# A change to a kernel

A Trainium2 kernel in raw Bass. Each change is traced through the code before it is run; then its result is given, and at the end why.

## The reference

~~~python
import numpy as np
import jax
import jax.numpy as jnp
def _softmax(x, axis=-1):
    return jax.nn.softmax(x, axis=axis)
def _gelu(x):
    return jax.nn.gelu(x, approximate=True)
def _silu(x):
    return jax.nn.silu(x)
def _sigmoid(x):
    return jax.nn.sigmoid(x)
def _layernorm(x, axis=-1, eps=1e-05):
    m = jnp.mean(x, axis=axis, keepdims=True)
    v = jnp.var(x, axis=axis, keepdims=True)
    return (x - m) / jnp.sqrt(v + eps)
def _scatter_add(tgt, idx, src, axis=0):
    return tgt.at[idx].add(src)
def _segment_sum(src, seg, n):
    return jax.ops.segment_sum(src, seg, n)
kernel_name = 'mk_seq_postln_d1_jaxref_r8_549e9b'
def setup_inputs(seed: int=0):
    np.random.seed(seed)
    _w = jnp.asarray
    def _L0_attn_setup():
        import jax, jax.numpy as jnp
        import numpy as np
        HEAD_NUM = 16
        NEG_BIG = 1000000.0
        key = jax.random.key(seed)
        ks = jax.random.split(key, 5)
        E = 128
        B, S = (1, 512)
        x = jax.random.normal(ks[0], (B, S, E), dtype=jnp.float32)
        W1 = jax.random.normal(ks[1], (E, 3 * E), dtype=jnp.float32) * (1.0 / np.sqrt(E))
        b1 = jax.random.normal(ks[2], (3 * E,), dtype=jnp.float32) * 0.02
        Wp = jax.random.normal(ks[3], (E, E), dtype=jnp.float32) * (1.0 / np.sqrt(E))
        bp = jax.random.normal(ks[4], (E,), dtype=jnp.float32) * 0.02
        return {'x': x, 'W1': W1, 'b1': b1, 'Wp': Wp, 'bp': bp}
    _L0_attn_in = _L0_attn_setup()
    def _L0_ffn_setup():
        import jax, jax.numpy as jnp
        import numpy as np
        DIM = 128
        def _reference_tuple_inner(x, W_r, W_k, W_v, mu_r, mu_k):
            B, T, C = x.shape
            x_prev = jnp.concatenate([jnp.zeros((B, 1, C), x.dtype), x[:, :-1, :]], axis=1)
            xr = mu_r * x + (1.0 - mu_r) * x_prev
            xk = mu_k * x + (1.0 - mu_k) * x_prev
            r = jax.nn.sigmoid(jnp.einsum('btc,dc->btd', xr, W_r))
            k = jnp.einsum('btc,dc->btd', xk, W_k)
            k_act = jnp.square(jax.nn.relu(k))
            out = r * jnp.einsum('btc,dc->btd', k_act, W_v)
            new_state = x[:, -1, :]
            return (out, new_state)
        key = jax.random.key(seed)
        ks = jax.random.split(key, 6)
        B, T, C = (8, 256, DIM)
        x = jax.random.normal(ks[0], (B, T, C), dtype=jnp.float32)
        s = 1.0 / np.sqrt(C)
        W_r = jax.random.uniform(ks[1], (C, C), jnp.float32, -s, s)
        W_k = jax.random.uniform(ks[2], (C, C), jnp.float32, -s, s)
        W_v = jax.random.uniform(ks[3], (C, C), jnp.float32, -s, s)
        mu_r = jax.random.uniform(ks[4], (C,), jnp.float32)
        mu_k = jax.random.uniform(ks[5], (C,), jnp.float32)
        return {'x': x, 'W_r': W_r, 'W_k': W_k, 'W_v': W_v, 'mu_r': mu_r, 'mu_k': mu_k}
    _L0_ffn_in = _L0_ffn_setup()
    _d = {'L0_attn_x': _L0_attn_in['x'], 'L0_attn_W1': _L0_attn_in['W1'], 'L0_attn_b1': _L0_attn_in['b1'], 'L0_attn_Wp': _L0_attn_in['Wp'], 'L0_attn_bp': _L0_attn_in['bp'], 'L0_ffn_W_r': _L0_ffn_in['W_r'], 'L0_ffn_W_k': _L0_ffn_in['W_k'], 'L0_ffn_W_v': _L0_ffn_in['W_v'], 'L0_ffn_mu_r': _L0_ffn_in['mu_r'], 'L0_ffn_mu_k': _L0_ffn_in['mu_k']}
    _x0 = _d['L0_attn_x']
    _d['L0_attn_x'] = jax.random.normal(jax.random.fold_in(jax.random.key(seed), 1), (16, 512, 128), dtype=_x0.dtype)
    del _x0
    return _d
def reference(L0_attn_x, L0_attn_W1, L0_attn_b1, L0_attn_Wp, L0_attn_bp, L0_ffn_W_r, L0_ffn_W_k, L0_ffn_W_v, L0_ffn_mu_r, L0_ffn_mu_k):
    def _L0_attn_ref(x, W1, b1, Wp, bp):
        import jax, jax.numpy as jnp
        import numpy as np
        HEAD_NUM = 16
        NEG_BIG = 1000000.0
        B, S, E = x.shape
        H = HEAD_NUM
        d = E // H
        dk = jnp.asarray(d, x.dtype) ** 0.5
        h = x @ W1 + b1
        h = jnp.swapaxes(h.reshape(B, S, H, 3 * d), 1, 2)
        q, k, v = (h[..., :d], h[..., d:2 * d], h[..., 2 * d:])
        w = jnp.einsum('bhqd,bhkd->bhqk', q, k) / dk
        mask = jnp.tril(jnp.ones((S, S), dtype=x.dtype))
        w = jax.nn.softmax(w * mask - (1.0 - mask) * NEG_BIG, axis=-1)
        a = jnp.einsum('bhqk,bhkd->bhqd', w, v)
        a = jnp.swapaxes(a, 1, 2).reshape(B, S, E)
        return a @ Wp + bp
    def _L0_ffn_ref(x, W_r, W_k, W_v, mu_r, mu_k):
        import jax, jax.numpy as jnp
        import numpy as np
        DIM = 128
        def _reference_tuple_inner(x, W_r, W_k, W_v, mu_r, mu_k):
            B, T, C = x.shape
            x_prev = jnp.concatenate([jnp.zeros((B, 1, C), x.dtype), x[:, :-1, :]], axis=1)
            xr = mu_r * x + (1.0 - mu_r) * x_prev
            xk = mu_k * x + (1.0 - mu_k) * x_prev
            r = jax.nn.sigmoid(jnp.einsum('btc,dc->btd', xr, W_r))
            k = jnp.einsum('btc,dc->btd', xk, W_k)
            k_act = jnp.square(jax.nn.relu(k))
            out = r * jnp.einsum('btc,dc->btd', k_act, W_v)
            new_state = x[:, -1, :]
            return (out, new_state)
        return _reference_tuple_inner(x, W_r, W_k, W_v, mu_r, mu_k)[0]
    x = L0_attn_x
    x = _layernorm(x + _L0_attn_ref(x, L0_attn_W1, L0_attn_b1, L0_attn_Wp, L0_attn_bp), axis=-1)
    x = _layernorm(x + _L0_ffn_ref(x, L0_ffn_W_r, L0_ffn_W_k, L0_ffn_W_v, L0_ffn_mu_r, L0_ffn_mu_k), axis=-1)
    return x
_drawn_inputs = setup_inputs
def setup_inputs(seed=0):
    import zlib
    import numpy as np
    out = dict(_drawn_inputs(seed))
    spreads = {}
    factors = {'L0_attn_b1': 3.065, 'L0_attn_bp': 2.784, 'L0_ffn_W_r': 3.182, 'L0_ffn_mu_r': 6.298}
    for name, (base, spread) in spreads.items():
        noise = np.random.default_rng([zlib.crc32(name.encode()), seed]).standard_normal(out[name].shape)
        drawn = base * np.exp(spread * noise) if base else spread * noise
        out[name] = jnp.asarray(drawn.astype(out[name].dtype))
    for name, factor in factors.items():
        out[name] = (out[name] * factor).astype(out[name].dtype)
    return out
~~~

## The kernel

This version passes the check below.

~~~python
from contextlib import ExitStack
import concourse.bass as bass
from concourse import mybir
F32 = mybir.dt.float32
BF16 = mybir.dt.bfloat16
ACT = mybir.ActivationFunctionType
ALU = mybir.AluOpType
AX_X = mybir.AxisListType.X
P = 128
BATCH, SEQ, E = 16, 512, 128
HEADS, DH = 16, 8
PAIRS = HEADS // 2
BLK = 128
HROWS = 64
QBLK = 64
NQBLK = SEQ // QBLK
TT = SEQ // P
CHUNKS = 5
GROUPS = 2 * CHUNKS
BANKS = 3
QUARTET = 4
TERMS = 6 * DH
MROWS = 2
LEADING = 3 * DH
MAXIMA = QUARTET * NQBLK
PARTS = 3
LOADED = 16 * 2 * 2 * 4
EPS = 1e-5
MASKED = -1e30
SCALE = DH ** -0.5
C_IDENT, C_DUP, C_MASK, C_END = 0, 128, 256, 320
OFFSET = {"X": 3, "A": 2, "S": 1, "T": 0, "D": -1, "E": -2}
FIRST_STEP, LAST_STEP = -3, 17
SPARE_USES = {
    ("X", "xT"): (6, 1),
    ("A", "q"): (0, 1), ("A", "k"): (1, 1),
    ("S", "v"): (5, 1), ("S", "max0"): (6, 0),
    ("T", "max1"): (1, 0), ("T", "sums0"): (8, 1),
    ("D", "sums1"): (2, 1), ("D", "attnT"): (3, 1), ("D", "project"): (5, 0), ("D", "hT"): (8, 0),
    ("E", "key"): (2, 0), ("E", "gate"): (3, 0), ("E", "value"): (4, 1),
}
LATE = ("T", "D", "E")
LEAD = 0
def bank(n):
    return n % BANKS
def bank_free(n):
    return n - BANKS + 1
def active(stage, b):
    return 0 <= b + OFFSET[stage] < BATCH
def before(stage, b):
    return min(max(b + OFFSET[stage], 0), BATCH)
def late(b, g):
    t = GROUPS * b + g + LEAD
    return t // GROUPS, t % GROUPS
def spare_bank(use, n):
    return 0
def spare_order():
    order = {}
    for b in range(FIRST_STEP, LAST_STEP + 1):
        for g in range(GROUPS):
            for place in range(2):
                due = [(stage, use, frame) for (stage, use), at in SPARE_USES.items()
                       for frame, fg in [late(b, g) if stage in LATE else (b, g)]
                       if at == (fg, place) and active(stage, frame)]
                assert len(due) <= 1, due
                order[b, g, place] = [(stage, use, before(stage, frame)) for stage, use, frame in due]
    return order
ORDER = spare_order()
def shifted(b, g, by):
    at = GROUPS * b + g + by
    return at // GROUPS, at % GROUPS, 0
def spare_counts():
    counts, used = {}, {}
    for uses in ORDER.values():
        for _, use, n in uses:
            k = spare_bank(use, n)
            counts[use, n] = used.get(k, 0)
            used[k] = counts[use, n] + 1
    return counts
COUNTS = spare_counts()
def exp_chunk(c, i):
    if c == CHUNKS - 1:
        return [(i - i % 2 + j, i % 2, 2, SEQ // 2 * j, SEQ // 2) for j in range(2)]
    head = (c // 2 + i) % 2
    if c % 2 == 0:
        return [(i, head, 0, 0, SEQ)]
    return [(i, head, 1, 0, SEQ - BLK), (i, head, 3, SEQ - BLK, BLK)]
def max_chunk(c):
    wide = SEQ - QBLK * c
    if c in (0, CHUNKS - 1):
        return [(NQBLK - 1 - c, 0, wide)]
    return [(NQBLK - 1 - c, 0, wide), (c - 1, wide, SEQ - wide)]
def half_of(i, hh):
    return hh ^ (i % 2)
def block_program(nc, x, W1, b1, Wp, bp, Wr, Wk, Wv, mu_r, mu_k, consts, out):
    with ExitStack() as ctx:
        def sb(name, shape, dt=F32):
            return ctx.enter_context(nc.sbuf_tensor(name, shape, dt))
        def ps(name, shape):
            return ctx.enter_context(nc.psum_tensor(name, shape, F32))
        def sem(name):
            return ctx.enter_context(nc.semaphore(name))
        cst = sb("cst", [P, C_END])
        ident = cst[:, C_IDENT:C_IDENT + P]
        dup = sb("dup", [P, P], BF16)
        qmask = sb("qmask", [P, 2, QBLK], BF16)
        w1 = sb("w1", [E, 3 * E])
        w1p = sb("w1p", [E, 3, E])
        wff = sb("wff", [E, 3, E])
        wffT = sb("wffT", [E, 3, E])
        wp = sb("wp", [E, E])
        rows = sb("rows", [1, 4 * E])
        rowsp = sb("rowsp", [1, 3, E])
        ones = sb("ones", [1, P])
        bias = sb("bias", [P, 2 * E])
        vcol = sb("vcol", [E, 1])
        mus = sb("mus", [P, 2])
        half_power = sb("half_power", [P, TT])
        xa = sb("xa", [P, TT, E])
        xT = sb("xT", [P, 2, SEQ])
        qk_rest = sb("qk_rest", [P, 2, SEQ])
        qk_parts = sb("qk_parts", [P, 2 * PARTS, SEQ], BF16)
        qop = sb("qop", [P, 2, PAIRS, SEQ], BF16)
        kop = sb("kop", [P, 2, PAIRS, SEQ], BF16)
        vop = sb("vop", [P, 2, TT, PAIRS, 2, 4 * DH])
        rowmax = sb("rowmax", [P, 2, PAIRS, NQBLK])
        negmax = sb("negmax", [MAXIMA, P])
        negmax_parts = sb("negmax_parts", [MAXIMA, MROWS, P], BF16)
        probs = sb("probs", [P, 2, QUARTET, SEQ])
        osum = sb("osum", [P, 2, SEQ])
        inv = sb("inv", [P, 2, TT, QUARTET, 2])
        attn = sb("attn", [P, TT, HEADS, DH])
        attnT = sb("attnT", [E, SEQ])
        xres = sb("xres", [P, TT, E])
        xbias = sb("xbias", [P, TT, E])
        y = sb("y", [P, TT, E])
        stats = sb("stats", [P, 2, TT, 6])
        moments = sb("moments", [P, 2, TT, 2])
        vareps = sb("vareps", [P, 2, TT])
        rstd = sb("rstd", [P, 2, TT])
        h = sb("h", [P, 2, TT, E])
        hT = sb("hT", [P, SEQ + 1])
        step_d = sb("step_d", [P, SEQ])
        scaled = sb("scaled", [P, 2, SEQ])
        mixed = sb("mixed", [P, 2, SEQ])
        krelu = sb("krelu", [P, SEQ])
        ksq = sb("ksq", [P, SEQ])
        gate = sb("gate", [P, SEQ])
        gated = sb("gated", [P, SEQ])
        z = sb("z", [P, TT, E])
        result = sb("result", [P, TT, E])
        tps = ps("tps", [P, BANKS, SEQ])
        sps = ps("sps", [P, BANKS, SEQ])
        ops = ps("ops", [P, SEQ])
        spare = ps("spare", [P, SEQ])
        d_parts = nc.dram_tensor("d_parts", (2, 2, 2, PAIRS, DH, PARTS, SEQ), BF16, kind="Internal").ap()
        d_max = nc.dram_tensor("d_max", (2, MROWS, 2, MAXIMA, QBLK), BF16, kind="Internal").ap()
        weights_in = sem("weights_in")
        kop_cleared = sem("kop_cleared")
        vop_cleared = sem("vop_cleared")
        setup_pe = sem("setup_pe")
        setup_act = sem("setup_act")
        setup_dve = sem("setup_dve")
        armed = sem("armed")
        xa_in = sem("xa_in")
        xres_in = sem("xres_in")
        spare_written = [sem("spare_written")]
        spare_read = [sem("spare_read")]
        qk_split = sem("qk_split")
        qk_high = sem("qk_high")
        qk_middle = sem("qk_middle")
        parts_out = sem("parts_out")
        ops_in = [sem("ops_in0"), sem("ops_in1")]
        s_done = sem("s_done")
        s_reduced = sem("s_reduced")
        max_high = sem("max_high")
        max_split = sem("max_split")
        max_out = sem("max_out")
        max_in = [sem("max_in0"), sem("max_in1")]
        t_done = sem("t_done")
        exp_done = sem("exp_done")
        masked = sem("masked")
        pv_done = sem("pv_done")
        o_copied = sem("o_copied")
        inv_done = sem("inv_done")
        xbias_done = sem("xbias_done")
        stats_done = sem("stats_done")
        moments_done = sem("moments_done")
        vareps_done = sem("vareps_done")
        rstd_done = sem("rstd_done")
        h_done = sem("h_done")
        step_done = sem("step_done")
        scaled_done = sem("scaled_done")
        mixed_done = sem("mixed_done")
        ksq_done = sem("ksq_done")
        z_done = sem("z_done")
        stats2_done = sem("stats2_done")
        moments2_done = sem("moments2_done")
        vareps2_done = sem("vareps2_done")
        rstd2_done = sem("rstd2_done")
        result_done = sem("result_done")
        stored = sem("stored")
        def wait(eng, semaphore, value):
            if value > 0:
                eng.wait_ge(semaphore, value)
        def is_written(eng, use, n, taken=None):
            if 0 <= n < BATCH and spare_bank(use, n) != taken:
                eng.wait_ge(spare_written[spare_bank(use, n)], COUNTS[use, n] + 1)
        def is_read(eng, use, n, taken=None):
            if 0 <= n < BATCH and spare_bank(use, n) != taken:
                eng.wait_ge(spare_read[spare_bank(use, n)], COUNTS[use, n] + 1)
        def part(i, t):
            return qk_parts[:, t if i == 0 else 2 * PARTS - 1 - t, :]
        spares = [spare]
        def run_steps(step):
            for b in range(FIRST_STEP, LAST_STEP + 1):
                step(b)
        block = ctx.enter_context(nc.Block())
        @block.sync
        def _(sp):
            for dst, src in (
                (cst[:], consts),
                (w1[:], W1),
                (wp[:], Wp),
                (wff[:, 0, :], Wr), (wff[:, 1, :], Wk), (wff[:, 2, :], Wv),
                (rows[:, 0:3 * E], b1.rearrange("(o n) -> o n", o=1)),
                (rows[:, 3 * E:], bp.rearrange("(o n) -> o n", o=1)),
                (mus[:, 0:1], mu_r.rearrange("(n o) -> n o", o=1)),
                (mus[:, 1:2], mu_k.rearrange("(n o) -> n o", o=1)),
            ):
                sp.dma_start(dst, src).then_inc(weights_in, 16)
            def load_operands(par, half):
                prs = slice(QUARTET * half, QUARTET * half + QUARTET)
                for hh in range(2):
                    r = HROWS * hh
                    for qk_i, operand, order in ((0, qop, (0, 0, 1)), (1, kop, (2, 1, 2))):
                        src = d_parts[par, qk_i, hh, prs]
                        for i, part in enumerate(order):
                            sp.dma_start(operand[r + DH * i:r + DH * i + DH, par, prs, :],
                                         src[:, :, part, :].rearrange("p d n -> d p n")).then_inc(ops_in[half], 16)
                        sp.dma_start(operand[r + LEADING:r + TERMS, par, prs, :],
                                     src.rearrange("p d t n -> (d t) p n")).then_inc(ops_in[half], 16)
            def load_max(par, half, count):
                wait(sp, max_split, count + 1)
                sp.dma_start(d_max[half].rearrange("i h r q -> r i h q"),
                             negmax_parts[:].rearrange("r i (h q) -> r i h q", h=2)).then_inc(max_out, 16)
                wait(sp, max_out, 16 * (count + 1))
                for hh in range(2):
                    r = HROWS * hh + TERMS
                    for odd in range(2):
                        sp.dma_start(qop[r:r + MROWS, par, QUARTET * half + odd:QUARTET * half + QUARTET:2, :],
                                     d_max[half, :, half_of(odd, hh)].rearrange(
                                         "i (p o a) q -> o i p (a q)", o=2, a=NQBLK)[odd])\
                            .then_inc(max_in[half], 16)
            def step(b):
                par, other = b % 2, 1 - b % 2
                if active("S", b):
                    wait(sp, parts_out, 16 * before("A", b))
                    wait(sp, t_done, 4 * GROUPS * before("T", b))
                    wait(sp, s_done, 4 * GROUPS * before("S", b))
                    load_operands(other, 1)
                if active("T", b):
                    load_max(par, 1, 2 * before("T", b) + 1)
                if active("X", b):
                    is_written(sp, "xT", before("X", b) - 1)
                    sp.dma_start(xa[:], x[b + OFFSET["X"]].rearrange("(t p) e -> p t e", p=P)).then_inc(xa_in, 16)
                if active("D", b):
                    wait(sp, xbias_done, before("D", b))
                    sp.dma_start(xres[:], x[b + OFFSET["D"]].rearrange("(t p) e -> p t e", p=P)).then_inc(xres_in, 16)
                if active("A", b):
                    wait(sp, qk_split, 2 * (before("A", b) + 1))
                    wait(sp, ops_in[0], LOADED * before("A", b))
                    wait(sp, ops_in[1], LOADED * before("S", b))
                    sp.dma_start(d_parts[par].rearrange("k h p d t n -> (h p d) k t n"),
                                 qk_parts[:].rearrange("r (k t) n -> r k t n", k=2)).then_inc(parts_out, 16)
                if active("A", b):
                    wait(sp, parts_out, 16 * (before("A", b) + 1))
                    if before("A", b) == 0:
                        sp.wait_ge(kop_cleared, 1)
                    if active("T", b):
                        wait(sp, t_done, 4 * GROUPS * before("T", b) + 4 * CHUNKS)
                    if active("S", b):
                        wait(sp, s_done, 4 * GROUPS * before("S", b) + 2 * GROUPS)
                    load_operands(par, 0)
                if active("S", b):
                    load_max(other, 0, 2 * before("S", b))
                if active("E", b):
                    wait(sp, result_done, before("E", b) + 1)
                    sp.dma_start(out[b + OFFSET["E"]].rearrange("(t p) e -> p t e", p=P), result[:]).then_inc(stored, 16)
            run_steps(step)
            sp.wait_ge(stored, 16 * BATCH)
        @block.tensor
        def _(pe):
            pe.wait_ge(weights_in, 16 * 10)
            for i in range(3):
                last = nc.tensor.transpose(spare[:, E * i:E * i + E], wff[:, i, :], ident)
            last.then_inc(setup_pe, 1)
            pe.wait_ge(setup_act, 1)
            pe.wait_ge(setup_dve, 1)
            for i in range(3):
                last = nc.tensor.matmul(spare[:, i:i + 1], rowsp[:, i, :], ones[:, 0:1], start=True, stop=True)
            last.then_inc(setup_pe, 1)
            pe.wait_ge(setup_act, 2)
            nc.tensor.matmul(spare[:, E:2 * E], ones[:], rows[:, 3 * E:], start=True, stop=False)
            nc.tensor.matmul(spare[:, E:2 * E], vcol[:].to_broadcast([E, P]), wp[:], start=False, stop=True)\
                .then_inc(setup_pe, 1)
            pe.wait_ge(armed, 1)
            def rowmax_transpose(spare, par, half):
                src = rowmax[:, par, QUARTET * half:QUARTET * half + QUARTET, :].rearrange("p a b -> p (a b)")
                return nc.tensor.transpose(spare[0:MAXIMA, 0:P], src, ident)
            def tokens_by_weights(spare, tokensT, weights):
                for t in range(TT):
                    last = nc.tensor.matmul(spare[:, P * t:P * t + P], tokensT[:, P * t:P * t + P], weights,
                                            start=True, stop=True)
                return last
            def spare_use(use, n):
                k, par = spare_bank(use, n), n % 2
                spare = spares[k]
                wait(pe, spare_read[k], COUNTS[use, n])
                if use == "xT":
                    wait(pe, xa_in, 16 * (n + 1))
                    for t in range(TT):
                        last = nc.tensor.transpose(spare[:, P * t:P * t + P], xa[:, t, :], ident)
                elif use in ("q", "k"):
                    is_read(pe, "xT", n, k)
                    last = nc.tensor.matmul(spare[:], w1p[:, "qk".index(use), :], xT[:, par], start=True, stop=True)
                elif use == "v":
                    is_read(pe, "xT", n, k)
                    last = tokens_by_weights(spare, xT[:, par], w1p[:, 2, :])
                elif use == "max0":
                    wait(pe, s_reduced, 4 * GROUPS * n + 2 * GROUPS)
                    last = rowmax_transpose(spare, par, 0)
                elif use == "max1":
                    wait(pe, s_reduced, 4 * GROUPS * (n + 1))
                    last = rowmax_transpose(spare, par, 1)
                elif use in ("sums0", "sums1"):
                    half = int(use[-1])
                    wait(pe, o_copied, 2 * n + half + 1)
                    for t in range(TT):
                        last = nc.tensor.transpose(spare[:, P * t:P * t + P], osum[:, half, P * t:P * t + P], ident)
                elif use == "attnT":
                    is_read(pe, "sums0", n, k)
                    is_read(pe, "sums1", n, k)
                    for t in range(TT):
                        last = nc.tensor.transpose(spare[:, P * t:P * t + P],
                                                   attn[:, t].rearrange("q h d -> q (h d)"), ident)
                elif use == "project":
                    is_read(pe, "attnT", n, k)
                    last = tokens_by_weights(spare, attnT, wp[:])
                elif use == "hT":
                    wait(pe, h_done, n + 1)
                    for t in range(TT):
                        last = nc.tensor.transpose(spare[:, P * t:P * t + P], h[:, par, t, :], ident)
                elif use == "key":
                    wait(pe, mixed_done, 2 * n + 2)
                    last = nc.tensor.matmul(spare[:], wffT[:, 1, :], mixed[:, 1, :], start=True, stop=True)
                elif use == "gate":
                    last = tokens_by_weights(spare, mixed[:, 0, :], wffT[:, 0, :])
                elif use == "value":
                    wait(pe, ksq_done, n + 1)
                    last = tokens_by_weights(spare, ksq, wffT[:, 2, :])
                last.then_inc(spare_written[k], 1)
            def t_chunks(batch, g, i):
                n, par = 4 * GROUPS * batch + 4 * g + i, batch % 2
                half, c = divmod(g, CHUNKS)
                if c == 0 and i == 0:
                    wait(pe, max_in[half], 64 * (batch + 1))
                wait(pe, exp_done, bank_free(n + 1))
                chunks = [exp_chunk(c, i), exp_chunk(c, i + 1)]
                for j in range(len(chunks[0])):
                    for k in range(2):
                        t, hh, a, off, w = chunks[k][j]
                        pair = QUARTET * half + t
                        r = slice(HROWS * hh, HROWS * hh + TERMS + MROWS)
                        last = nc.tensor.matmul(tps[:, bank(n + k), off:off + w],
                                                kop[r, par, pair, BLK * a:BLK * a + BLK],
                                                qop[r, par, pair, BLK * a:SEQ], start=True, stop=True)
                        if j == len(chunks[0]) - 1:
                            last.then_inc(t_done, 1)
            def s_masks(batch, g, i):
                n = 4 * GROUPS * batch + 4 * g + i
                half, c = divmod(g, CHUNKS)
                wait(pe, s_reduced, bank_free(n + 1))
                blocks = max_chunk(c)
                for k in range(2):
                    r = slice(HROWS * k, HROWS * k + QBLK)
                    dst = sps[:, bank(n + k), :]
                    if len(blocks) == 1:
                        dst, src = dst[:, blocks[0][2] - QBLK:blocks[0][2]], qmask[r, 0, :]
                    else:
                        apart = blocks[1][2]
                        dst = dst[:, SEQ - 2 * apart:].rearrange("p (j s) -> p j s", j=2)[:, :, apart - QBLK:]
                        src = qmask[r]
                    nc.tensor.matmul(dst, dup[r, :], src, start=True, stop=False, skip_group_check=True)
            def s_chunks(batch, g, i):
                n, par = 4 * GROUPS * batch + 4 * g + i, batch % 2
                half, c = divmod(g, CHUNKS)
                if c == 0 and i == 0:
                    wait(pe, ops_in[half], LOADED * (batch + 1))
                blocks = max_chunk(c)
                for j, (a, off, w) in enumerate(blocks):
                    for k in range(2):
                        pair = QUARTET * half + i + k
                        for hh in range(2):
                            r = slice(HROWS * hh, HROWS * hh + TERMS)
                            out = HROWS * half_of(i + k, hh)
                            last = nc.tensor.matmul(sps[out:out + QBLK, bank(n + k), off:off + w],
                                                    qop[r, par, pair, QBLK * a:QBLK * a + QBLK],
                                                    kop[r, par, pair, 0:w], start=False,
                                                    stop=j == len(blocks) - 1, skip_group_check=True)
                        if j == len(blocks) - 1:
                            last.then_inc(s_done, 1)
            def pv(batch, g):
                par = batch % 2
                half, c = divmod(g, CHUNKS)
                if c == 0:
                    wait(pe, o_copied, 2 * batch + half)
                    if half == 0:
                        is_read(pe, "v", batch)
                wait(pe, masked, GROUPS * batch + g + 1)
                by_pair = sorted((t, hh, j, i) for i in range(QUARTET)
                                 for j, (t, hh, _, _, _) in enumerate(exp_chunk(c, i)))
                per_pair = len(by_pair) // QUARTET
                for k in range(per_pair):
                    for t in range(QUARTET):
                        _, hh, j, i = by_pair[per_pair * t + k]
                        _, _, a, off, w = exp_chunk(c, i)[j]
                        last = nc.tensor.matmul(ops[32 * t:32 * t + 32, BLK * a:SEQ],
                                                vop[:, par, a, QUARTET * half + t, hh, :],
                                                probs[:, g % 2, i, off:off + w],
                                                start=c == 0, stop=c == CHUNKS - 1, skip_group_check=True)
                last.then_inc(pv_done, 1)
            def step(b):
                for g in range(GROUPS):
                    tb, tg = late(b, g)
                    for i in range(0, QUARTET, 2):
                        if active("T", tb):
                            t_chunks(before("T", tb), tg, i)
                        if active("S", b):
                            s_masks(before("S", b), g, i)
                            s_chunks(before("S", b), g, i)
                        for _, use, n in ORDER[b, g, i // 2]:
                            spare_use(use, n)
                    if tg == 0 and active("D", tb):
                        pv(before("D", tb), GROUPS - 1)
                    elif tg > 0 and active("T", tb):
                        pv(before("T", tb), tg - 1)
            run_steps(step)
        @block.scalar
        def _(act):
            act.wait_ge(setup_pe, 1)
            nc.scalar.copy(wffT[:, 0:2].rearrange("p a b -> p (a b)"), spare[:, 0:2 * E])
            nc.scalar.activation(wffT[:, 2, :], spare[:, 2 * E:3 * E], ACT.Copy, scale=0.5).then_inc(setup_act, 1)
            act.wait_ge(setup_pe, 2)
            nc.scalar.copy(bias[:, 0:2], spare[:, 0:2])
            nc.scalar.copy(vcol[:], spare[:, 2:3]).then_inc(setup_act, 1)
            act.wait_ge(setup_pe, 3)
            nc.scalar.copy(bias[:, E:2 * E], spare[:, E:2 * E]).then_inc(setup_act, 1)
            act.wait_ge(setup_act, 3)
            act.wait_ge(armed, 1)
            def spare_use(use, n):
                if use in ("sums0", "sums1", "project", "value"):
                    return
                k, par = spare_bank(use, n), n % 2
                spare = spares[k]
                if use in ("max0", "max1"):
                    wait(act, max_split, 2 * n + int(use[-1]))
                is_written(act, use, n)
                if use == "xT":
                    ins = nc.scalar.copy(xT[:, par], spare[:])
                elif use == "v":
                    if n == 0:
                        act.wait_ge(vop_cleared, 2)
                    wait(act, pv_done, GROUPS * (n - 1))
                    for hh in range(2):
                        ins = nc.scalar.copy(vop[:, par, :, :, hh, DH * hh:DH * hh + DH],
                                             spare[:].rearrange("k (t p h d) -> k h t p d", t=TT, p=PAIRS, h=2)[:, hh])
                elif use == "attnT":
                    ins = nc.scalar.copy(attnT[:], spare[:])
                elif use in ("q", "k"):
                    i = "qk".index(use)
                    wait(act, parts_out, 16 * n)
                    nc.scalar.activation(part(i, 0), spare[:], ACT.Identity, bias=bias[:, i:i + 1])\
                        .then_inc(qk_high, 1)
                    return
                elif use in ("max0", "max1"):
                    ins = nc.scalar.activation(negmax[:], spare[0:MAXIMA, 0:P], ACT.Copy, scale=-1.0)
                elif use == "hT":
                    wait(act, mixed_done, 2 * n)
                    ins = nc.scalar.copy(hT[:, 1:SEQ + 1], spare[:])
                elif use == "key":
                    wait(act, ksq_done, n)
                    ins = nc.scalar.activation(krelu[:], spare[:], ACT.Relu)
                elif use == "gate":
                    is_read(act, "value", n - 1, k)
                    ins = nc.scalar.activation(gate[:], spare[:], ACT.Tanh, scale=0.5)
                ins.then_inc(spare_read[k], 1)
            def exp_chunk_of(batch, g, i):
                half, c = divmod(g, CHUNKS)
                if i == 0:
                    wait(act, pv_done, GROUPS * batch + g - 1)
                n = 4 * GROUPS * batch + 4 * g + i
                wait(act, t_done, n + 1)
                nc.scalar.activation(probs[:, g % 2, i, :], tps[:, bank(n), :], ACT.Exp, scale=SCALE)\
                    .then_inc(exp_done, 1)
            def copy_o(n, half):
                is_written(act, ("sums0", "sums1")[half], n - 1)
                wait(act, pv_done, GROUPS * n + CHUNKS * (half + 1))
                nc.scalar.copy(osum[:, half, :], ops[:]).then_inc(o_copied, 1)
            def split_middle(n, i):
                is_read(act, "qk"[i], n)
                nc.scalar.copy(part(i, 1), qk_rest[:, i, :]).then_inc(qk_middle, 1)
            def scale_steps(n):
                wait(act, step_done, n + 1)
                wait(act, mixed_done, 2 * n)
                for i in range(2):
                    nc.scalar.activation(scaled[:, i, :], step_d[:], ACT.Copy, scale=mus[:, i:i + 1])\
                        .then_inc(scaled_done, 1)
            def step(b):
                for g in range(GROUPS):
                    tb, tg = late(b, g)
                    for place in range(2):
                        if active("T", tb):
                            exp_chunk_of(before("T", tb), tg, 2 * place)
                            exp_chunk_of(before("T", tb), tg, 2 * place + 1)
                        for _, use, n in ORDER[b, g, place]:
                            spare_use(use, n)
                        if place == 0 and tg == 1 and active("D", tb):
                            copy_o(before("D", tb), 1)
                        if place == 0 and tg == CHUNKS + 1 and active("T", tb):
                            copy_o(before("T", tb), 0)
                    if g in (1, 2) and active("A", b):
                        split_middle(before("A", b), g - 1)
                    if tg == 9 and active("D", tb):
                        scale_steps(before("D", tb))
            run_steps(step)
        @block.vector
        def _(dve):
            nc.vector.memset(ones[:], 1.0)
            nc.vector.memset(hT[:, 0:1], 0.0)
            dve.wait_ge(weights_in, 16 * 10)
            nc.vector.tensor_copy(dup[:], cst[:, C_DUP:C_DUP + P])
            for j in range(2):
                nc.vector.tensor_copy(qmask[:, j, :], cst[:, C_MASK:C_MASK + QBLK])
            for i in range(3):
                order = "c (h p d) -> c h p d" if i < 2 else "c (p h d) -> c h p d"
                nc.vector.tensor_copy(
                    w1p[:, i, :].rearrange(order, h=2, d=DH),
                    w1[:].rearrange("c (p h i d) -> c i h p d", h=2, i=3, d=DH)[:, i])
                last = nc.vector.tensor_copy(
                    rowsp[:, i, :].rearrange(order, h=2, d=DH),
                    rows[:, 0:3 * E].rearrange("c (p h i d) -> c i h p d", h=2, i=3, d=DH)[:, i])
            last.then_inc(setup_dve, 1)
            dve.wait_ge(setup_dve, 1)
            dve.wait_ge(setup_act, 3)
            nc.vector.memset(half_power[:], -0.5).then_inc(armed, 1)
            def reduce_chunk(batch, g, i):
                n, par = 4 * GROUPS * batch + 4 * g + i, batch % 2
                half, c = divmod(g, CHUNKS)
                wait(dve, s_done, n + 1)
                for a, off, w in max_chunk(c):
                    last = nc.vector.reduce_max(rowmax[:, par, QUARTET * half + i, a:a + 1],
                                                sps[:, bank(n), off:off + w], axis=AX_X)
                last.then_inc(s_reduced, 1)
            def layer_norm_moments(src, i, n, done_stats, done_moments):
                for t in range(TT):
                    last = nc.vector.bn_stats(out=stats[:, i, t, :], in_=src[:, t, :])
                last.then_inc(done_stats, 1)
                wait(dve, done_stats, n + 1)
                for t in range(TT):
                    last = nc.vector.bn_aggr(out=moments[:, i, t, :], in_=stats[:, i, t, :])
                last.then_inc(done_moments, 1)
            def spare_use(use, n):
                if use not in ("q", "k", "sums0", "sums1", "project", "value"):
                    return
                k = spare_bank(use, n)
                spare = spares[k]
                if use in ("q", "k"):
                    i = "qk".index(use)
                    wait(dve, qk_high, 2 * n + i + 1)
                    wait(dve, qk_split, 2 * (n - 1) + i + 1)
                    last = nc.vector.scalar_tensor_tensor(qk_rest[:, i, :], spare[:], bias[:, i:i + 1], part(i, 0),
                                                          ALU.add, ALU.subtract)
                elif use in ("sums0", "sums1"):
                    half = int(use[-1])
                    is_written(dve, use, n)
                    is_written(dve, "attnT", n - 1, k)
                    tiles = spare[:].rearrange("q (t r s h d) -> q s t r h d", t=TT, r=QUARTET, s=2, h=2)
                    nc.vector.reciprocal(inv[:, half], tiles[:, 1, :, :, :, 0]).then_inc(inv_done, 1)
                    wait(dve, inv_done, 2 * n + half + 1)
                    for t in range(TT):
                        last = nc.vector.tensor_tensor(
                            attn[:, t, DH * half:DH * half + DH].rearrange("q (r h) d -> q r h d", h=2),
                            tiles[:, 0, t], inv[:, half, t].unsqueeze(3).to_broadcast([P, QUARTET, 2, DH]), ALU.mult)
                elif use == "project":
                    wait(dve, xbias_done, n + 1)
                    is_written(dve, use, n)
                    last = nc.vector.tensor_tensor(y[:].rearrange("p t e -> p (t e)"), spare[:],
                                                   xbias[:].rearrange("p t e -> p (t e)"), ALU.add)
                elif use == "value":
                    wait(dve, z_done, n)
                    is_read(dve, "gate", n, k)
                    is_written(dve, use, n)
                    last = nc.vector.scalar_tensor_tensor(gated[:], gate[:], 1.0, spare[:], ALU.add, ALU.mult)
                last.then_inc(spare_read[k], 1)
            def normalise(i, n, src, dst, done_rstd, done):
                wait(dve, done_rstd, n + 1)
                for t in range(TT):
                    last = nc.vector.tensor_scalar(dst[:, t, :], src[:, t, :], moments[:, i, t, 0:1],
                                                   rstd[:, i, t:t + 1], ALU.subtract, ALU.mult)
                last.then_inc(done, 1)
            def step(b):
                for g in range(GROUPS):
                    tb, tg = late(b, g)
                    if active("S", b):
                        reduce_chunk(before("S", b), g, 0)
                        reduce_chunk(before("S", b), g, 1)
                    for _, use, n in ORDER[b, g, 0]:
                        spare_use(use, n)
                    if tg == 7 and active("D", tb):
                        n = before("D", tb)
                        wait(dve, z_done, n - 1)
                        normalise(0, n, y, h[:, n % 2], rstd_done, h_done)
                    if tg == 9 and active("E", tb):
                        n = before("E", tb)
                        wait(dve, stored, 16 * n)
                        normalise(1, n, z, result, rstd2_done, result_done)
                    if tg == 5 and active("D", tb):
                        n = before("D", tb)
                        is_read(dve, "project", n)
                        layer_norm_moments(y, 0, n, stats_done, moments_done)
                    if tg == 6 and active("E", tb):
                        n = before("E", tb)
                        wait(dve, z_done, n + 1)
                        layer_norm_moments(z, 1, n, stats2_done, moments2_done)
                    if active("S", b):
                        reduce_chunk(before("S", b), g, 2)
                        reduce_chunk(before("S", b), g, 3)
                    for _, use, n in ORDER[b, g, 1]:
                        spare_use(use, n)
            run_steps(step)
        @block.gpsimd
        def _(pool):
            nc.gpsimd.memset(vop[:], 0.0).then_inc(vop_cleared, 1)
            nc.gpsimd.memset(kop[:], 1.0).then_inc(kop_cleared, 1)
            pool.wait_ge(vop_cleared, 1)
            for hh in range(2):
                last = nc.gpsimd.memset(vop[:].rearrange("k b t p h c -> k (b t p) h c")[
                    :, :, hh, (2 + hh) * DH:(3 + hh) * DH], 1.0)
            last.then_inc(vop_cleared, 1)
            pool.wait_ge(armed, 1)
            def mask_group(batch, g):
                wait(pool, exp_done, 4 * GROUPS * batch + 4 * g + 4)
                for _, _, _, off, _ in exp_chunk(g % CHUNKS, 0):
                    v = probs[:, g % 2, :, off:off + BLK]
                    last = nc.gpsimd.affine_select(out=v, in_=v, compare_op=ALU.is_ge, fill=0.0, base=0,
                                                   pattern=[[0, QUARTET], [1, BLK]], channel_multiplier=-1)
                last.then_inc(masked, 1)
            def split_low(n, i):
                wait(pool, qk_middle, 2 * n + i + 1)
                nc.gpsimd.tensor_tensor(part(i, 2), qk_rest[:, i, :], part(i, 1), ALU.subtract).then_inc(qk_split, 1)
            def split_max(n, half):
                m = 2 * n + half
                is_read(pool, ("max0", "max1")[half], n)
                wait(pool, max_out, 16 * m)
                nc.gpsimd.tensor_scalar(negmax_parts[:, 0, :], negmax[:], 1.0, 0.0, ALU.mult, ALU.add).then_inc(max_high, 1)
                wait(pool, max_high, m + 1)
                nc.gpsimd.tensor_tensor(negmax_parts[:, 1, :], negmax[:], negmax_parts[:, 0, :], ALU.subtract)\
                    .then_inc(max_split, 1)
            def inverse_deviation(i, n, done_moments, done_eps, done_rstd):
                wait(pool, done_moments, n + 1)
                nc.gpsimd.tensor_scalar(vareps[:, i, :], moments[:, i, :, 1], EPS, None, ALU.add).then_inc(done_eps, 1)
                wait(pool, done_eps, n + 1)
                nc.gpsimd.tensor_tensor(rstd[:, i, :], vareps[:, i, :], half_power[:], ALU.pow).then_inc(done_rstd, 1)
            def mix_step(n):
                is_read(pool, "hT", n)
                nc.gpsimd.tensor_tensor(step_d[:], hT[:, 1:SEQ + 1], hT[:, 0:SEQ], ALU.subtract)\
                    .then_inc(step_done, 1)
            def mix_sum(n):
                for i in range(2):
                    wait(pool, scaled_done, 2 * n + i + 1)
                    nc.gpsimd.tensor_tensor(mixed[:, i, :], scaled[:, i, :], hT[:, 0:SEQ], ALU.add)\
                        .then_inc(mixed_done, 1)
            def step(b):
                for g in range(GROUPS):
                    tb, tg = late(b, g)
                    if tg == 0 and active("E", tb):
                        mix_sum(before("E", tb))
                    if tg == 3 and active("E", tb):
                        n = before("E", tb)
                        is_read(pool, "key", n)
                        nc.gpsimd.tensor_tensor(ksq[:], krelu[:], krelu[:], ALU.mult).then_inc(ksq_done, 1)
                    for half, use in enumerate(("max0", "max1")):
                        for _, due, n in ORDER.get(shifted(b, g, -1), []):
                            if due == use:
                                split_max(n, half)
                    if g in (2, 3) and active("A", b):
                        split_low(before("A", b), g - 2)
                    if tg == 3 and active("D", tb):
                        n = before("D", tb)
                        wait(pool, xres_in, 16 * (n + 1))
                        is_read(pool, "project", n - 1)
                        nc.gpsimd.tensor_tensor(xbias[:], xres[:],
                                                bias[:, E:2 * E].unsqueeze(1).to_broadcast([P, TT, E]),
                                                ALU.add).then_inc(xbias_done, 1)
                    if tg == 5 and active("E", tb):
                        n = before("E", tb)
                        is_read(pool, "value", n)
                        wait(pool, result_done, n)
                        nc.gpsimd.tensor_tensor(z[:].rearrange("p t e -> p (t e)"), gated[:],
                                                h[:, n % 2].rearrange("p t e -> p (t e)"), ALU.add).then_inc(z_done, 1)
                    if tg == 6 and active("D", tb):
                        inverse_deviation(0, before("D", tb), moments_done, vareps_done, rstd_done)
                    if tg == 7 and active("E", tb):
                        inverse_deviation(1, before("E", tb), moments2_done, vareps2_done, rstd2_done)
                    if tg == 9 and active("D", tb):
                        mix_step(before("D", tb))
                    if active("T", tb):
                        mask_group(before("T", tb), tg)
            run_steps(step)
def shape_constants(np):
    c = np.zeros((P, C_END), np.float32)
    c[:, C_IDENT:C_IDENT + P] = np.eye(P)
    c[:, C_DUP:C_DUP + P] = np.tile(np.eye(QBLK), (2, 2))
    c[:, C_MASK:C_MASK + QBLK] = np.tile(np.triu(np.full((QBLK, QBLK), MASKED), 1), (2, 1))
    return c
INPUTS = ["L0_attn_x", "L0_attn_W1", "L0_attn_b1", "L0_attn_Wp", "L0_attn_bp",
          "L0_ffn_W_r", "L0_ffn_W_k", "L0_ffn_W_v", "L0_ffn_mu_r", "L0_ffn_mu_k"]
def kernel(**inputs):
    import numpy as np
    import concourse.bacc as bacc
    from concourse.bass_utils import run_bass_kernel_spmd
    nc = bacc.Bacc("TRN2", target_bir_lowering=False, num_devices=1)
    arrays = {name: np.ascontiguousarray(inputs[name]) for name in INPUTS}
    arrays["shape_constants"] = shape_constants(np)
    args = [nc.dram_tensor(name, a.shape, mybir.dt.from_np(a.dtype), kind="ExternalInput").ap()
            for name, a in arrays.items()]
    args.append(nc.dram_tensor("out", (BATCH, SEQ, E), F32, kind="ExternalOutput").ap())
    block_program(nc, *args)
    return run_bass_kernel_spmd(nc, [arrays], core_ids=[0]).results[0]["out"]
~~~

## The check

Each version is built for the chip and then run in the instruction-level simulator with its race detector on. The run must end, and the outputs must be finite and agree with the reference within bounds. A version can fail by a data race, a semaphore race, a deadlock, NaN or inf, wrong values, a read of memory that it has not written, or a refusal by the build. The simulator fills memory that was never written with NaN and refuses most reads of bytes that still belong to an earlier tile.

## Change 1, to the kernel above

~~~diff
--- before.py
+++ after.py
@@ -410,10 +410,10 @@
                                                     stop=j == len(blocks) - 1, skip_group_check=True)
                         if j == len(blocks) - 1:
                             last.then_inc(s_done, 1)
-            def pv(batch, g):
+            def pv(batch, g, part):
                 par = batch % 2
                 half, c = divmod(g, CHUNKS)
-                if c == 0:
+                if c == 0 and part == 0:
                     wait(pe, o_copied, 2 * batch + half)
                     if half == 0:
                         is_read(pe, "v", batch)
@@ -421,15 +421,20 @@
                 by_pair = sorted((t, hh, j, i) for i in range(QUARTET)
                                  for j, (t, hh, _, _, _) in enumerate(exp_chunk(c, i)))
                 per_pair = len(by_pair) // QUARTET
-                for k in range(per_pair):
+                for k in range(per_pair) if per_pair == 1 else range(part, part + 1):
                     for t in range(QUARTET):
                         _, hh, j, i = by_pair[per_pair * t + k]
                         _, _, a, off, w = exp_chunk(c, i)[j]
-                        last = nc.tensor.matmul(ops[32 * t:32 * t + 32, BLK * a:SEQ],
+                        first = BLK * a
+                        if per_pair == 1:
+                            w = w // 2
+                            off, first = off + w * part, first + w * part
+                        last = nc.tensor.matmul(ops[32 * t:32 * t + 32, first:first + w],
                                                 vop[:, par, a, QUARTET * half + t, hh, :],
                                                 probs[:, g % 2, i, off:off + w],
                                                 start=c == 0, stop=c == CHUNKS - 1, skip_group_check=True)
-                last.then_inc(pv_done, 1)
+                if part == 1:
+                    last.then_inc(pv_done, 1)
             def step(b):
                 for g in range(GROUPS):
                     tb, tg = late(b, g)
@@ -441,10 +446,10 @@
                             s_chunks(before("S", b), g, i)
                         for _, use, n in ORDER[b, g, i // 2]:
                             spare_use(use, n)
-                    if tg == 0 and active("D", tb):
-                        pv(before("D", tb), GROUPS - 1)
-                    elif tg > 0 and active("T", tb):
-                        pv(before("T", tb), tg - 1)
+                        if tg == 0 and active("D", tb):
+                            pv(before("D", tb), GROUPS - 1, i // 2)
+                        elif tg > 0 and active("T", tb):
+                            pv(before("T", tb), tg - 1, i // 2)
             run_steps(step)
         @block.scalar
         def _(act):
~~~

### Trace

1. The hunks, in order.
 - Hunk 1: `pv` gains a parameter `part`. The waits on `o_copied` and on `v` run only for `part == 0` of chunk 0.
 - Hunk 2: for `per_pair == 1` (chunks 0 and 2) each matmul into `ops` is halved in columns, w 512 → 256. For `per_pair == 2` each call issues one of the two k passes. `pv_done` is raised only in part 1. The `start=c == 0` flag is unchanged.
 - Hunk 3: the `pv` calls move inside the `for i in range(0, QUARTET, 2)` loop, with part = i // 2 = 0, 1.
 - PSUM: `ops`, one bank of [128, 512] fp32. Semaphores: `masked`, `o_copied`, `pv_done`, and `spare_read` for `v`.

2. Shapes and indices.
 - Chunk 0, i=0: `exp_chunk` gives (0, 0, 0, 0, 512). Part 0 has off 0, first 0, w 256; part 1 has off 256, first 256, w 256.
 - Chunk 1: entries (i, head, 1, 0, 384) and (i, head, 3, 384, 128). Part 0 writes columns 128:512 and part 1 writes 384:512.
 - Chunk 4: two entries per t, each with a=2, first 256, w 256, columns 256:512.
 - Moving and output widths agree in all of them. `part` shadows the helper `part(i, t)` only inside `pv`, which does not call it.

3. Does the earlier `wait(pe, masked, GROUPS * batch + g + 1)` deadlock?
 - In group tg, part 0 now waits for the mask of group tg-1 before `t_chunks(tg, 2)` is issued.
 - That mask needs the four exps of group tg-1. Their matmuls were all issued in PE's group tg-1, and they wait for `pv_done` of groups up to tg-3.
 - Pool reaches `mask_group(tg-1)` at the end of its own iteration tg-1. What it waits for there (for example `value` at (4,1) for its work at tg 5, or `hT` at (8,0) for tg 9) was issued by PE in group tg-1 or earlier. No cycle.

4. Does the earlier `o_copied` wait deadlock?
 - At tg=1 part 0, `pv(batch, 0, 0)` waits for `copy_o(n, 1)`, which ACT issues in tg 1, place 0. Before it ACT runs exps 0 and 1 of that group and `max1`. PE issued both exps' matmuls and the `max1` transpose before calling `pv`.
 - `copy_o` itself needs `pv_done` of group 9, raised by part 1 at tg=0.
 - The second half has the same shape: at tg=6, `copy_o(n, 0)` follows exps 0 and 1 and `max0`, all issued ahead of `pv`, and needs `pv_done` of group 4 from tg=5. That is satisfiable.

5. Is one `pv_done` on part 1 enough?
 - The Trainium skill's TensorE page says MATMULs start and complete in program order, so the increment on part 1's last matmul covers part 0. ACT's rewrite of `probs[:, g % 2]` waits on `pv_done`, so the reads of both parts are covered.
 - Part 1 of chunk 0 skips the waits, but it follows part 0 in the same queue.

6. Now the accumulation flags. Chunk 0 had one matmul per quadrant t, `start=True`, over all 512 columns. There are now two per quadrant, both with `start=True`: part 0 on columns 0:256 and later part 1 on 256:512 of the same bank and partitions 32t:32t+32. What happens to the bits of columns 0:256?
 - The Trainium skill's PSUM page states that a `first_mm` matmul clears the written bits over the whole 2 KiB bank on the quadrants it writes, not merely the columns it names.
 - Part 1 therefore clears the bits that part 0 set. The data of columns 0:256 stays, with bits clear; columns 256:512 have bits set.
 - The kernel itself depends on this rule: `s_masks` uses `start=True` on a few columns of `sps`, and the `start=False` matmuls elsewhere in the bank must overwrite.

7. Following columns 0:128 (queries 0..127) of quadrant t = i.
 - Chunk 0: head i % 2, key block a=0. Its 16 rows of v products and row sums are in place, with bits clear after part 1.
 - Chunk 1: starts at column 128; columns 0:128 untouched.
 - Chunk 2, part 0: head (1+i) % 2, a=0, columns 0:256, `start=False`. Bits are clear at 0:128, so it overwrites all 32 rows.
 - Its `vop[:, par, 0, pair, hh, :]` holds v at DH*hh, ones at (2+hh)*DH, and zeros elsewhere from `memset(vop[:], 0.0)`. The rows of head i % 2 therefore become sums of finite probabilities times 0, exactly 0.
 - Chunk 3 covers 128:512 and chunk 4 covers 256:512; neither reaches columns 0:128.
 - So for queries 0..127 one head of each pair ends with value rows 0 and row-sum rows 0.

8. Columns 128:256: chunk 1 part 0 finds clear bits and overwrites, losing key block 0 for head i % 2. It sets the bits, so later chunks add. Those sums are nonzero but wrong. Columns 256:512 keep their bits and come out right.

9. What consumes the zero? `copy_o` moves `ops` to `osum`, the transpose into `spare` carries it over, and `nc.vector.reciprocal(inv[:, half], tiles[:, 1, :, :, :, 0])` takes 1/0, giving inf in `inv` for token tile t=0. Next `attn` = `tiles[:, 0, t]` × `inv` = 0 × inf = NaN. That enters `attnT`, the projection, both layer norms, and the output for 128 tokens of every batch. It occurs in the first batch and under any timing.

10. Could the group check refuse it first? The matmuls carry `skip_group_check=True`. Output partitions 32t and one bank are unchanged, so operand legality is as in the wider form. For bank conflicts, ACT's read of `ops` stays bracketed by `pv_done` before it and the `o_copied` wait before part 0.

11. Weighing. Waits and ordering close. The certain fault is the second `start=True` in chunk 0, which drops part 0's bits, leaves a zero softmax denominator, and turns into inf and then NaN. The finite errors in columns 128:256 rank behind it. The forecast is a failure by inf in `inv` and NaN in `attn`.

Verdict before the run: it produces NaN or inf (chance of passing: 3 in 100).

### Result

The version produced NaN or inf.

~~~text
NonfiniteError: inv has 4096 nonfinite elements, 50%
~~~

## Trying a fix

Steps 6, 7 and 9 found it: a second `start=True` in chunk 0 leads to zero row sums and nonfinite `inv`. The 4096 elements are half of its 8192; how they divide is not shown. Only part 0 may clear the bits.

~~~diff
--- before.py
+++ after.py
@@ -433,5 +433,5 @@
                                                 vop[:, par, a, QUARTET * half + t, hh, :],
                                                 probs[:, g % 2, i, off:off + w],
-                                                start=c == 0, stop=c == CHUNKS - 1, skip_group_check=True)
+                                                start=c == 0 and part == 0, stop=c == CHUNKS - 1, skip_group_check=True)
                 if part == 1:
                     last.then_inc(pv_done, 1)
~~~

Part 0 clears each quadrant's bits across the bank, so part 1 with `start=False` overwrites columns 256:512 and leaves the bits of columns 0:256 set. Chunks 1 to 4 then add everywhere. No wait or count changes. The remaining risk is a deadlock or race hidden by the first failure, or a second source for the large count; the waits traced in steps 3 to 5 make that small. Chance of passing: 93 in 100.

The patched version passed the check.

The patched version passes, so the split `pv` calls with their waits and single `pv_done` hold in the simulator; it was not run on a chip. The patch cures the fault and gives up nothing of the change. The try's "half of its 8192" need not mean the tensor: the broadcast operand `inv[:, half, t]` at t=0 also has 128 × 4 × 2 × 8 = 8192 elements, and 512 infinities × 8 copies give 4096, a likely reading.

## Why change 1 failed

By the Trainium skill's PSUM page, which decides the case, a start clears the written bits of the whole 2 KiB bank on the quadrants written. In the original kernel one full-width matmul per quadrant in chunk 0 protected the flag: no second start followed it before the sums were copied out. A chip would lose the sums too, by measured rules and without an error (not run).

The trace in hindsight. The forecast was right, and by the real cause. Steps 6 and 7 decided it: the bank-wide clear, then the chunk 2 overwrite at columns 0:128. One count in step 9 is false: the NaN would reach 129 output tokens per batch, not 128, since `mix_step` and `mix_sum` read the previous token from `hT[:, 0:SEQ]`, so token 128 takes in token 127. The trace did not predict the message's count. The questions of deadlock in steps 3 and 4, and of the single `pv_done` in step 5, are settled for the simulator by the patched version, which keeps the split calls and their waits. The NaN in `attn` (step 9) and the finite errors in columns 128:256 (step 8) were not shown by a run; the patched version has neither source, since part 0's bits survive there.

To carry over. When the first matmul of a sum is split by columns within one PSUM bank and quadrant, and later matmuls add to the columns of every piece, check that only the first piece issued carries the start flag, since a later start clears the bits of columns already written.
